# FFN activation quantiser: the round-off and bf16 conversion of all tiles but the last moved from VectorE to GpSimd, with the buffer hand-offs that follow

A Trainium2 kernel in raw Bass, reviewed for correctness before it was run.

## The reference

~~~python
import numpy as np
import jax
import jax.numpy as jnp
def _softmax(x, axis=-1):
    return jax.nn.softmax(x, axis=axis)
def _gelu(x):
    return jax.nn.gelu(x, approximate=True)
def _silu(x):
    return jax.nn.silu(x)
def _sigmoid(x):
    return jax.nn.sigmoid(x)
def _layernorm(x, axis=-1, eps=1e-05):
    m = jnp.mean(x, axis=axis, keepdims=True)
    v = jnp.var(x, axis=axis, keepdims=True)
    return (x - m) / jnp.sqrt(v + eps)
def _scatter_add(tgt, idx, src, axis=0):
    return tgt.at[idx].add(src)
def _segment_sum(src, seg, n):
    return jax.ops.segment_sum(src, seg, n)
kernel_name = 'mk_xattn_ffn_d1_seqx_r4_d64875'
def setup_inputs(seed: int=0):
    np.random.seed(seed)
    _w = jnp.asarray
    def _rec_inputs():
        import jax
        import jax.numpy as jnp
        _rk = jax.random.key(seed)
        x = -0.000125 + 0.9999 * jax.random.normal(jax.random.fold_in(_rk, 1), (8, 256, 512), jnp.float32)
        _lenS = 256 - jax.random.randint(jax.random.fold_in(_rk, 7), (8,), 0, max(1, 256 // 4) + 1, jnp.int32)
        _lenS2 = 256 - jax.random.randint(jax.random.fold_in(_rk, 8), (8,), 0, max(1, 256 // 4) + 1, jnp.int32)
        _ctx_2048P = jax.random.normal(jax.random.fold_in(_rk, 11), (8, 16, 512), jnp.float32)
        _ctx_2048c = jax.random.dirichlet(jax.random.fold_in(_rk, 511), 0.3 * jnp.ones((16,), jnp.float32), (8, 256))
        _ctx_2048t = jnp.einsum('bsk,bkd->bsd', _ctx_2048c, _ctx_2048P)
        _ctx_2048t = _ctx_2048t * jax.lax.rsqrt(jnp.mean(jnp.square(_ctx_2048t)) + 1e-12) * 0.953939
        ctx_2048 = -1.52775e-05 + 0.999936 * (_ctx_2048t + 0.3 * jax.random.normal(jax.random.fold_in(_rk, 611), (8, 256, 512), jnp.float32))
        _validS = jnp.arange(256)[None, :] < _lenS[:, None]
        _validS2 = jnp.arange(256)[None, :] < _lenS2[:, None]
        _causal = jnp.tril(jnp.ones((256, 256), dtype=bool))
        mask_BxS2_ff1 = jnp.where(jnp.ones((8, 256), dtype=bool), 1.0, 0.0).astype(jnp.float32)
        return (x, ctx_2048, mask_BxS2_ff1)
    x, ctx_2048, mask_BxS2_ff1 = _rec_inputs()
    def _L0_xattn_setup():
        import jax, jax.numpy as jnp
        import numpy as np
        H = 512
        NH = 16
        HD = H // NH
        FD = 64
        key = jax.random.key(seed)
        ks = jax.random.split(key, 12)
        B, S = (4, 1024)
        s = 1.0 / np.sqrt(H)
        sf = 1.0 / np.sqrt(HD)
        return {'query': jax.random.normal(ks[0], (B, S, H), jnp.float32), 'key': jax.random.normal(ks[1], (B, S, H), jnp.float32), 'value': jax.random.normal(ks[2], (B, S, H), jnp.float32), 'attention_mask': jnp.ones((B, S), jnp.float32), 'Wq': jax.random.normal(ks[3], (H, H), jnp.float32) * s, 'bq': jnp.zeros((H,), jnp.float32), 'Wk': jax.random.normal(ks[4], (H, H), jnp.float32) * s, 'bk': jnp.zeros((H,), jnp.float32), 'Wv': jax.random.normal(ks[5], (H, H), jnp.float32) * s, 'bv': jnp.zeros((H,), jnp.float32), 'Wqf': jax.random.normal(ks[6], (FD, HD), jnp.float32) * sf, 'Wkf': jax.random.normal(ks[7], (FD, HD), jnp.float32) * sf, 'Wo': jax.random.normal(ks[8], (H, H), jnp.float32) * s, 'bo': jnp.zeros((H,), jnp.float32)}
    _L0_xattn_all = _L0_xattn_setup()
    _L0_xattn_in = {k: v for k, v in _L0_xattn_all.items() if k in ('Wq', 'bq', 'Wk', 'bk', 'Wv', 'bv', 'Wqf', 'Wkf', 'Wo', 'bo')}
    del _L0_xattn_all
    def _L0_ffn_setup():
        import jax, jax.numpy as jnp
        import numpy as np
        EPS = 1e-05
        LN_EPS = 1e-06
        def activation_quant(x):
            scale = 127.0 / jnp.clip(jnp.max(jnp.abs(x), axis=-1, keepdims=True), EPS, None)
            return jnp.clip(jnp.round(x * scale), -128.0, 127.0) / scale
        def weight_quant(w):
            scale = 1.0 / jnp.clip(jnp.mean(jnp.abs(w)), EPS, None)
            return jnp.clip(jnp.round(w * scale), -1.0, 1.0) / scale
        def bit_linear(x, w):
            xq = x + jax.lax.stop_gradient(activation_quant(x) - x)
            wq = w + jax.lax.stop_gradient(weight_quant(w) - w)
            return jnp.einsum('bsh,oh->bso', xq, wq)
        def subln(x, g):
            var = jnp.mean(jnp.square(x), axis=-1, keepdims=True)
            return x * jax.lax.rsqrt(var + LN_EPS) * g
        key = jax.random.key(seed)
        k1, k2, k3, k4 = jax.random.split(key, 4)
        H, I = (512, 2048)
        B, S = (4, 512)
        return {'x': jax.random.normal(k1, (B, S, H), dtype=jnp.float32), 'w_gate': jax.random.normal(k2, (I, H), dtype=jnp.float32) * 0.02, 'w_up': jax.random.normal(k3, (I, H), dtype=jnp.float32) * 0.02, 'w_down': jax.random.normal(k4, (H, I), dtype=jnp.float32) * 0.02, 'subln_weight': jnp.ones((I,), dtype=jnp.float32)}
    _L0_ffn_all = _L0_ffn_setup()
    _L0_ffn_in = {k: v for k, v in _L0_ffn_all.items() if k in ('w_gate', 'w_up', 'w_down', 'subln_weight')}
    del _L0_ffn_all
    return {'x': x, 'ctx_2048': ctx_2048, 'mask_BxS2_ff1': mask_BxS2_ff1, 'L0_xattn_Wq': _L0_xattn_in['Wq'], 'L0_xattn_bq': _L0_xattn_in['bq'], 'L0_xattn_Wk': _L0_xattn_in['Wk'], 'L0_xattn_bk': _L0_xattn_in['bk'], 'L0_xattn_Wv': _L0_xattn_in['Wv'], 'L0_xattn_bv': _L0_xattn_in['bv'], 'L0_xattn_Wqf': _L0_xattn_in['Wqf'], 'L0_xattn_Wkf': _L0_xattn_in['Wkf'], 'L0_xattn_Wo': _L0_xattn_in['Wo'], 'L0_xattn_bo': _L0_xattn_in['bo'], 'L0_ffn_w_gate': _L0_ffn_in['w_gate'], 'L0_ffn_w_up': _L0_ffn_in['w_up'], 'L0_ffn_w_down': _L0_ffn_in['w_down'], 'L0_ffn_subln_weight': _L0_ffn_in['subln_weight']}
def reference(x, ctx_2048, mask_BxS2_ff1, L0_xattn_Wq, L0_xattn_bq, L0_xattn_Wk, L0_xattn_bk, L0_xattn_Wv, L0_xattn_bv, L0_xattn_Wqf, L0_xattn_Wkf, L0_xattn_Wo, L0_xattn_bo, L0_ffn_w_gate, L0_ffn_w_up, L0_ffn_w_down, L0_ffn_subln_weight):
    import jax
    import jax.numpy as jnp
    def _L0_xattn_ref(query, key, value, attention_mask, Wq, bq, Wk, bk, Wv, bv, Wqf, Wkf, Wo, bo):
        import jax, jax.numpy as jnp
        import numpy as np
        H = 512
        NH = 16
        HD = H // NH
        FD = 64
        B, Sq, _ = query.shape
        Sk = key.shape[1]
        def heads(x, W, b, S):
            return (x @ W.T + b).reshape(B, S, NH, HD).transpose(0, 2, 1, 3)
        q = heads(query, Wq, bq, Sq)
        k = heads(key, Wk, bk, Sk)
        v = heads(value, Wv, bv, Sk)
        q_prime = jax.nn.relu(jnp.einsum('bhnd,fd->bhnf', q, Wqf))
        k_prime = jax.nn.relu(jnp.einsum('bhnd,fd->bhnf', k, Wkf))
        k_prime = k_prime * attention_mask[:, None, :, None]
        kv = jnp.einsum('bhnf,bhne->bhfe', k_prime, v)
        qkv = jnp.einsum('bhmf,bhfe->bhme', q_prime, kv)
        k_sum = jnp.sum(k_prime, axis=2)
        qk_sum = jnp.einsum('bhmf,bhf->bhm', q_prime, k_sum)[..., None]
        out = qkv / (qk_sum + 1e-08)
        out = out.transpose(0, 2, 1, 3).reshape(B, Sq, H)
        return out @ Wo.T + bo
    def _L0_ffn_ref(x, w_gate, w_up, w_down, subln_weight):
        import jax, jax.numpy as jnp
        import numpy as np
        EPS = 1e-05
        LN_EPS = 1e-06
        def activation_quant(x):
            scale = 127.0 / jnp.clip(jnp.max(jnp.abs(x), axis=-1, keepdims=True), EPS, None)
            return jnp.clip(jnp.round(x * scale), -128.0, 127.0) / scale
        def weight_quant(w):
            scale = 1.0 / jnp.clip(jnp.mean(jnp.abs(w)), EPS, None)
            return jnp.clip(jnp.round(w * scale), -1.0, 1.0) / scale
        def bit_linear(x, w):
            xq = x + jax.lax.stop_gradient(activation_quant(x) - x)
            wq = w + jax.lax.stop_gradient(weight_quant(w) - w)
            return jnp.einsum('bsh,oh->bso', xq, wq)
        def subln(x, g):
            var = jnp.mean(jnp.square(x), axis=-1, keepdims=True)
            return x * jax.lax.rsqrt(var + LN_EPS) * g
        gate = bit_linear(x, w_gate)
        up = bit_linear(x, w_up)
        activated = up * jnp.square(jax.nn.relu(gate))
        activated = subln(activated, subln_weight)
        return bit_linear(activated, w_down)
    x = x + _L0_xattn_ref(_layernorm(x, axis=-1), ctx_2048, ctx_2048, mask_BxS2_ff1, L0_xattn_Wq, L0_xattn_bq, L0_xattn_Wk, L0_xattn_bk, L0_xattn_Wv, L0_xattn_bv, L0_xattn_Wqf, L0_xattn_Wkf, L0_xattn_Wo, L0_xattn_bo)
    x = x + _L0_ffn_ref(_layernorm(x, axis=-1), L0_ffn_w_gate, L0_ffn_w_up, L0_ffn_w_down, L0_ffn_subln_weight)
    return x
_drawn_inputs = setup_inputs
def setup_inputs(seed=0):
    import zlib
    import numpy as np
    out = dict(_drawn_inputs(seed))
    spreads = {'L0_xattn_bq': (0.0, 0.502),
     'L0_xattn_bk': (0.0, 0.502),
     'L0_xattn_bv': (0.0, 0.1),
     'L0_xattn_bo': (0.0, 0.1),
     'L0_ffn_subln_weight': (1.0, 0.2)}
    factors = {}
    for name, (base, spread) in spreads.items():
        noise = np.random.default_rng([zlib.crc32(name.encode()), seed]).standard_normal(out[name].shape)
        drawn = base * np.exp(spread * noise) if base else spread * noise
        out[name] = jnp.asarray(drawn.astype(out[name].dtype))
    for name, factor in factors.items():
        out[name] = (out[name] * factor).astype(out[name].dtype)
    return out
~~~

## The kernel before

This version passed the check below.

Parts that the change does not touch are left out, as marked.

~~~python
from contextlib import ExitStack
import concourse.bass as bass
from concourse import mybir
F32 = mybir.dt.float32
F16 = mybir.dt.float16
BF16 = mybir.dt.bfloat16
I16 = mybir.dt.int16
I8 = mybir.dt.int8
ALU = mybir.AluOpType
ACT = mybir.ActivationFunctionType
AX_X = mybir.AxisListType.X
RADD = bass.bass_isa.ReduceOp.add
P = 128
B, S, H = 8, 256, 512
NH, HD, FD, FF = 16, 32, 64, 2048
T = B * S
NT = T // P
GT = 4
G = NT // GT
GN = GT * P
BPG = GN // S
TPB = S // P
KC = H // P
PAIRS = NH // 2
FK = FF // P
NC = 3 * KC
ROUND = 1.5 * 2.0 ** 23
CW = FF // 2
NCH = NC * FF // CW
CPM = NCH // 3
KVW = 2 * HD + 2
XT = 3
STATS2_AT = range(2, 8)
LARGEST2_AT, SCALE2_AT, QUANTISE2_AT, CUBES2_AT = 8, 9, (10, 11), 11
NB = FF // 512
PAIRED = 3
EARLY = 12
QUAD = P // HD
W_SCALE = 16.0
F_SCALE = 4.0
KV_DOWN = 2.0 ** -8
DEN_SCALE = W_SCALE * F_SCALE * 4.0
LN_EPS, SUB_EPS, CLIP_EPS, DEN_EPS = 1e-5, 1e-6, 1e-5, 1e-8
def units(text):
    return [(u[0], int(u[1:])) for u in text.split()]
TURNS = [
    units(
        "F0 F1 F2 F3 F4 F5 F6 F7 Q0 Q1 S0 S1 S2 S3 "
        "R0 R1 R2 R3 Q2 Q3 K0 V0 R4 R5 R6 R7 K1 K2 "
        "N0 N1 K3 N2 N3 N4 N5 V1 V2 W0 N6 N7 V3 "),
    units(
        "F0 F1 F2 F3 O0 F4 F5 O1 F6 F7 S0 S1 Q0 Q1 "
# ... lines 53 to 66 left out
LAST_BANKS = {"N0": 4, "N1": 5, "N2": 6, "N3": 7, "N4": 4, "N5": 5, "N6": 6, "N7": 7,
              "O2": 2, "O3": 3, "P0": 6, "P1": 7, "P2": 6, "P3": 7}
ACT_AFTER = [
# ... lines 70 to 136 left out
DVE_AFTER = [
# ... lines 138 to 176 left out
STAGES = {
# ... lines 178 to 182 left out
    "R": "qfT: query features, transposed",
    "N": "numerators and denominators of the attention",
    "O": "output projection",
    "G": "gate and up products of a quarter of an FFN tile",
    "W": "total of a matrix's absolute raw weights, on all partitions",
}
PER = {s: sum(1 for u in TURNS[1] if u[0] == s) for s in STAGES}
OWN = [s for s in STAGES if s != "G"]
# ... lines 191 to 196 left out
def lay_out():
# ... lines 198 to 201 left out
    for o in range(G):
        n = 0
        for at, u in zip(TURNS[o], turn(o)):
            if u[0] in "NS" and u[2] % 2 == 0 and n % 8 == 7:
                n += 1
            first = LAST_BANKS.get(f"{at[0]}{at[1]}", n % 8) if o == G - 1 else n % 8
            if u[0] == "G":
                first = 2 * (u[2] % PAIRED)
            taken = (first, first + 1) if u[0] == "G" else (first,)
            assert u[0] == "G" or held[first][0] != "G"
            bank[u], before[u] = first, [held[k] for k in taken]
# ... lines 213 to 216 left out
BANK, BEFORE = lay_out()
# ... lines 218 to 232 left out
def layer_kernel(nc, x, ctxT, maskT, wqT, wkT, wvT, woT, wqfT, wkfT, bqT, bkT, bv, bo, wffn, sublnw, out):
    with ExitStack() as top:
        def keep(name, shape, dt=F32):
            return top.enter_context(nc.sbuf_tensor(name, shape, dt))
        ps = top.enter_context(nc.psum_tensor("ps", [P, 8, 512], F32))
        xs = keep("xs", [P, NT, H])
        tern = keep("tern", [P, NC, FF], BF16)
        xq = keep("xq", [P, NT, H], I8)
        xmax = keep("xmax", [P, NT])
# ... lines 242 to 246 left out
        xqb_ok = top.enter_context(nc.semaphore("xqb_ok"))
        xqT_in = [top.enter_context(nc.semaphore(f"xqT_in_{k}")) for k in range(XT)]
        ln2 = SecondLN(keep, lambda name: top.enter_context(nc.semaphore(name)), xs, xq, xmax)
        layer(nc, ps, xs, tern, area, ln2, wmean, x, ctxT, maskT, wqT, wkT, wvT, woT, wqfT, wkfT,
              bqT, bkT, bv, bo, wffn, xq, xqb, xqT, xqb_ok, xqT_in, xmax, sublnw, out)
def layer(nc, ps, xs, tern, area, ln2, wmean, x, ctxT, maskT, wqT, wkT, wvT, woT, wqfT, wkfT,
          bqT, bkT, bv, bo, wffn, xq, xqb, xqT, xqb_ok, xqT_in, xmax, sublnw, out):
    with ExitStack() as ctx:
        def sb(name, shape, dt=F32):
            return ctx.enter_context(nc.sbuf_tensor(name, shape, dt))
        def sem(name):
            return ctx.enter_context(nc.semaphore(name))
# ... lines 259 to 308 left out
        RAW = NC * FF // 2 // CW
# ... lines 310 to 365 left out
        SUM_ORDER = ((0, 1, 2, 3, 4, 5, 6, 7), (1, 3, 5, 7, 0, 2, 4, 6), (4, 5, 6, 7, 0, 1, 2, 3))
# ... lines 367 to 372 left out
        HALF = FF // 2
        w32 = w16[:, :, :, :].rearrange("p k c n -> p (k c n)").bitcast(F32)
        subln = w32[:, 0:FF]
        relu = w32[:, 2 * FF:2 * FF + 1024].rearrange("p (k n) -> p k n", k=2)
        square = w32[:, 2 * FF + 1024:3 * FF].bitcast(BF16)
        relu2 = qkT[:, :, :, :].rearrange("p k c n -> p (k c n)").bitcast(F32).rearrange("p (k n) -> p k n", k=R2)
        acts = (w32[:, FF:2 * FF], fh[:, :].bitcast(F32))
        actg = (v16[:, :, :, :, :].rearrange("p k t a n -> p (k t a n)").bitcast(F32)[:, 0:FF], fl[:, :].bitcast(F32))
        aq = [b.rearrange("p k n -> p (k n)").bitcast(BF16) for b in (xn2[:, :, :], o2[:, :, :])]
        aqT = [b.bitcast(BF16).rearrange("p c (k n) -> p (c k) n", n=P) for b in (ctxh[:, :, :], ctxl[:, :, :])]
        res = o32
# ... lines 384 to 396 left out
        cube_ok, sd_ok, qs_ok = sem("cube_ok"), sem("sd_ok"), sem("qs_ok")
        scaled_ok, aq_ok = sem("scaled_ok"), sem("aq_ok")
        D_filled, res_ok = sem("D_filled"), sem("res_ok")
        aqT_in = [sem(f"aqT_in_{k}") for k in range(2)]
        last_aqT_in = [sem(f"last_aqT_in_{h}") for h in range(2)]
        out_done = [sem(f"out_done_{k}") for k in range(2)]
# ... lines 403 to 411 left out
        def down_bank(s):
            return ps[:, 6 + s % 2, :]
        def landed_in(s, ring):
            return 16 * (s // ring + 1)
        block = ctx.enter_context(nc.Block())
        @block.sync
        def _(sp):
# ... lines 419 to 453 left out
            def raw_down_again(k):
                if k < 2:
                    sp.wait_ge(filled["V"], G * GT)
                else:
                    sp.wait_ge(filled["Q"], G * KC)
                sp.dma_start(again[k], wffn[2 * CPM + CPM // 2 + k]).then_inc(again_in[k], 16)
# ... lines 460 to 534 left out
            sp.wait_ge(filled["V"], G * GT)
            sp.dma_start(subln, sublnw.rearrange("(a n) -> a n", a=1).broadcast_to((P, FF))).then_inc(subln_in, 16)
            raw_down_again(0)
            raw_down_again(1)
# ... lines 539 to 547 left out
            for s in range(NT + 3):
# ... lines 549 to 558 left out
                if s == NT:
                    sp.wait_ge(D_filled, s - 2)
                    for h in range(2):
                        sp.wait_ge(aq_ok, s + h)
                        sp.dma_start_transpose(aqT[(s - 1) % 2][:, FK // 2 * h:FK // 2 * h + FK // 2],
                                               aq[(s - 1) % 2][:, HALF * h:HALF * h + HALF])\
                            .then_inc(last_aqT_in[h], 16)
                elif 1 <= s < NT:
                    sp.wait_ge(aq_ok, s)
                    if s >= 3:
                        sp.wait_ge(D_filled, s - 2)
                    sp.dma_start_transpose(aqT[(s - 1) % 2], aq[(s - 1) % 2])\
                        .then_inc(aqT_in[(s - 1) % 2], 16)
            for k in range(2):
                sp.wait_ge(out_done[k], 16 * NT // 2)
        @block.gpsimd
        def _(pool):
            nc.gpsimd.memset(featf, 0.0).then_inc(feat_zero, 1)
            nc.gpsimd.memset(magic[:, 0:1], ROUND).then_inc(magic_ok, 1)
            nc.gpsimd.memset(magic[:, 1:2], -ROUND).then_inc(magic_ok, 1)
            nc.gpsimd.memset(zero[:, :], 0.0).then_inc(magic_ok, 1)
            nc.gpsimd.memset(ones[:, :], 1.0).then_inc(magic_ok, 1)
            nc.gpsimd.memset(eps[:, :], SUB_EPS).then_inc(magic_ok, 1)
            nc.gpsimd.memset(kvf[:, :, :, :], 0.0).then_inc(kv_zero, 1)
            def mask_columns(o):
                if o == G:
                    return
                if o > 0:
                    pool.wait_ge(filled["S"], o * 2 * BPG)
                for m, v in ((maskh, vh), (maskl, vl)):
                    nc.gpsimd.tensor_copy(v[:, :, :, 2 * HD], m[:, o * GT:o * GT + GT].unsqueeze(2)
                                          .broadcast_to((P, GT, PAIRS))).then_inc(mask_cols, 1)
            def context_high(o):
                if o == G:
                    return
                pool.wait_ge(ctx_in[o], 16)
                pool.wait_ge(filled["K"], o * KC)
                pool.wait_ge(filled["V"], o * GT)
                pool.wait_ge(magic_ok, 3)
                nc.gpsimd.tensor_tensor(ctxh[:, 0, :], ctxf[:, 0, :], zero[:, :].broadcast_to((P, GN)), ALU.add)\
                    .then_inc(ctx_high, 1)
                for c in range(1, KC):
                    nc.gpsimd.tensor_scalar(ctxh[:, c, :], ctxf[:, c, :], 1.0, 0.0, ALU.mult, ALU.add)\
                        .then_inc(ctx_high, 1)
            def context_low(o):
                if o == G:
                    return
                for c in range(KC):
                    pool.wait_ge(ctx_high, o * KC + c + 1)
                    nc.gpsimd.tensor_tensor(ctxl[:, c, :], ctxf[:, c, :], ctxh[:, c, :], ALU.subtract)\
                        .then_inc(ctx_split, 1)
            def add_bias(o, t):
                pool.wait_ge(bo_in, 16)
                pool.wait_ge(xn_ok, o * GT + t + 1)
                xt = xs[:, o * GT + t, :]
                nc.gpsimd.tensor_tensor(xt, xt, bob[:, :], ALU.add).then_inc(xb_ok, 1)
            def x_tile(o, t):
                n = o * GT + t
                pool.wait_ge(xn_ok, n + 1)
                if n > 3:
                    pool.wait_ge(xT_in[n % 2], landed(n - 2))
                pool.wait_ge(magic_ok, 3)
                x, both = normed(n), split_x(n)
                nc.gpsimd.tensor_tensor(both[:, 0:H], x, zero[:, :].broadcast_to((P, H)), ALU.add).then_inc(xn_high, 1)
                pool.wait_ge(xn_high, n + 1)
                nc.gpsimd.tensor_tensor(both[:, H:2 * H], x, both[:, 0:H], ALU.subtract).then_inc(xn_split, 1)
            def o_tile(o, t):
                n = o * GT + t
                pool.wait_ge(drained["N"], 2 * n + 2)
                if n > 1:
                    pool.wait_ge(oT_in[n % 2], landed(n - 2))
                else:
                    pool.wait_ge(xT_in[n % 2], landed(GT - 2 + n))
                nc.gpsimd.tensor_tensor(o2[:, n % 2, 0:H], o32[:, n % 2, :], zero[:, :].broadcast_to((P, H)), ALU.add)\
                    .then_inc(o_high, 1)
                pool.wait_ge(o_high, n + 1)
                nc.gpsimd.tensor_tensor(o2[:, n % 2, H:2 * H], o32[:, n % 2, :], o2[:, n % 2, 0:H], ALU.subtract)\
                    .then_inc(o_split, 1)
            def kv_low(o):
                pool.wait_ge(kv_high, o + 1)
                nc.gpsimd.tensor_tensor(kvl[:, :], kvf[:, :], kvh[:, :], ALU.subtract).then_inc(kv_split, 1)
            for t in range(GT):
                x_tile(0, t)
            pool.wait_ge(bias_ok, 4)
            mask_columns(0)
            context_high(1)
            context_low(1)
            mask_columns(1)
            add_bias(0, 0)
            kv_low(0)
            x_tile(1, 0)
            add_bias(0, 1)
            add_bias(0, 2)
            x_tile(1, 1)
            o_tile(0, 0)
            x_tile(1, 2)
            o_tile(0, 1)
            o_tile(0, 2)
            x_tile(1, 3)
            add_bias(0, 3)
            o_tile(0, 3)
            add_bias(1, 0)
            context_high(2)
            context_low(2)
            x_tile(2, 0)
            add_bias(1, 1)
            x_tile(2, 1)
            kv_low(1)
            x_tile(2, 2)
            o_tile(1, 0)
            o_tile(1, 1)
            add_bias(1, 2)
            x_tile(2, 3)
            o_tile(1, 2)
            add_bias(1, 3)
            mask_columns(2)
            o_tile(1, 3)
            context_high(3)
            context_low(3)
            x_tile(3, 0)
            kv_low(2)
            add_bias(2, 0)
            x_tile(3, 1)
            x_tile(3, 2)
            o_tile(2, 0)
            add_bias(2, 1)
            o_tile(2, 1)
            x_tile(3, 3)
            o_tile(2, 2)
            add_bias(2, 2)
            o_tile(2, 3)
            add_bias(2, 3)
            mask_columns(3)
            def subln_quarter(s, c):
                if c == 0 and s + 2 < NT:
                    j = s + 2
                    pool.wait_ge(xqT_in[s % XT], landed_in(s, XT))
                    pool.wait_ge(quantised, j // 2 + 1)
                    nc.gpsimd.tensor_copy(xqb[:, j % 2, :], xq[:, j, :]).then_inc(xqb_ok, 1)
                if s == 0 and c == 0:
                    pool.wait_ge(subln_in, 16)
                    pool.wait_ge(filled["S"], G * 2 * BPG)
                if c == 0 and s > 1:
                    pool.wait_ge(aq_ok, s - 1)
                q = slice(512 * c, 512 * c + 512)
                pool.wait_ge(acts_ok, NB * s + c + 1)
                nc.gpsimd.tensor_tensor(actg[s % 2][:, q], acts[s % 2][:, q], subln[:, q], ALU.mult)\
                    .then_inc(actg_ok, 1)
            pool.wait_ge(quantised, 1)
            for j in range(2):
                nc.gpsimd.tensor_copy(xqb[:, j, :], xq[:, j, :]).then_inc(xqb_ok, 1)
            add_bias(3, 0)
            kv_low(3)
            o_tile(3, 0)
            o_tile(3, 1)
            subln_quarter(0, 0)
            o_tile(3, 2)
            o_tile(3, 3)
            subln_quarter(0, 1)
            add_bias(3, 1)
            subln_quarter(0, 2)
            add_bias(3, 2)
            subln_quarter(0, 3)
            add_bias(3, 3)
            for s in range(1, NT):
                for c in range(NB):
                    subln_quarter(s, c)
        @block.scalar
        def _(act):
            for c in range(KC):
                act.wait_ge(wk_in[c], 16)
                nc.scalar.activation(wh["k"][:, c], wf["k"][:, c], ACT.Copy, scale=W_SCALE).then_inc(wk_high, 1)
                act.wait_ge(ctx0_in[c], 16)
                nc.scalar.activation(ctxh[:, c], ctxf[:, c], ACT.Copy).then_inc(ctx_high, 1)
            def weight(n):
                act.wait_ge(w_in[n], 16)
                nc.scalar.activation(wh[n][:, :, :], wf[n], ACT.Copy, scale=W_SCALE).then_inc(w_high, 1)
            def hi(stage, count, out, in_, func, **kw):
                act.wait_ge(filled[stage], count)
                nc.scalar.activation(out, in_, func, **kw).then_inc(high[stage], 1)
            def hi_k(o, m):
                hi("K", o * KC + m + 1, qkTh[:, m, :], ps[:, BANK["K", o, m], :], ACT.Identity, bias=bqk[:, 0, m:m + 1])
            def hi_v(o, t):
                hi("V", o * GT + t + 1, vh[:, t, :, 0:2 * HD],
                   ps[:, BANK["V", o, t], :].rearrange("p (a e) -> p a e", a=PAIRS),
                   ACT.Copy, scale=masks[:, o * GT + t:o * GT + t + 1])
            def root(var, ready, to, done, count):
                act.wait_ge(ready, count)
                nc.scalar.activation(to[:, :], var[:, :], ACT.Sqrt).then_inc(done, 1)
            def normalise(o, t):
                n = o * GT + t
                act.wait_ge(rstd_ok, o + 1)
                if n > 2:
                    act.wait_ge(xn_split, n if n > GT - 1 else 1)
                nc.scalar.activation(normed(n), xs[:, n, :], ACT.Identity, bias=shift[:, t:t + 1],
                                     scale=rstd[:, t:t + 1]).then_inc(xn_ok, 1)
# ... lines 755 to 771 left out
            def weigh(m, n):
                slot, uses = raw_place(m, SUM_ORDER[m][n])
                if m == 0 and n == 0:
                    act.wait_ge(w_low, 1)
                act.wait_ge(raw_in[slot], 16 * uses)
# ... lines 777 to 793 left out
            def extra(o, what, at):
                if what == "kvh":
# ... lines 796 to 798 left out
                    nc.scalar.activation(kvh[:, :], kvf[:, :], ACT.Copy).then_inc(kv_high, 1)
                if what == "wo" and o == 0:
                    weight("o")
                if what == "weigh" and o < 3:
                    weigh(o, at)
                if what == "root1" and o + 1 < G:
                    root(lnv, ln_var, sd, ln_sd, o + 2)
                if what == "norm" and o + 1 < G:
                    normalise(o + 1, at)
                if what == "root2" and o > 0:
                    root(ln2.var, ln2.var_ok, ln2.sd, ln2.sd_ok, o)
                if what == "chunk" and o > 0:
                    chunk((o - 1) * CPM + at)
            def quarter(s, c):
# ... lines 813 to 833 left out
            def scaled(s):
                act.wait_ge(qs_ok, s + 1)
                width = FF if s < NT - 1 else HALF
                for at in range(0, FF, width):
                    part = actg[s % 2][:, at:at + width]
                    nc.scalar.activation(part, part, ACT.Identity, bias=magic[:, 0:1], scale=qs[:, s:s + 1])\
                        .then_inc(scaled_ok, 1)
            def step(s, c):
                quarter(s, c)
                if c == 0 and s > 0:
                    squares(s - 1)
                    root_of_sum(s - 1)
                if c == 2 and s > 0:
                    scaled(s - 1)
                if c == 3 and s == LARGEST2_AT:
                    root(ln2.var, ln2.var_ok, ln2.sd, ln2.sd_ok, G)
            for o in range(G):
                for at, (stage, g, i) in zip(TURNS[o], turn(o)):
                    if stage in "FQRKV":
# ... lines 853 to 863 left out
                        elif stage == "R":
                            act.wait_ge(filled["S"], g * 2 * BPG + (2 if i < QUAD else 4))
                            hi("R", g * PAIRS + i + 1, qf[0][:, i, :], acc, ACT.Relu)
                        elif stage == "K":
                            act.wait_ge(filled["R"], o * PAIRS + (i // 2 + 1) * QUAD)
                            hi_k(g, i)
                        elif stage == "V":
                            act.wait_ge(filled["S"], o * 2 * BPG + (2 if i < TPB else 4))
                            hi_v(g, i)
                    elif stage == "G":
                        step(*divmod(i, NB))
                    for what, *n in ACT_AFTER[o].get(at, ()):
                        extra(o, what, n[0] if n else None)
            for u in range(EARLY, NB * NT):
                step(*divmod(u, NB))
# ... lines 879 to 882 left out
        def _(dve):
# ... lines 884 to 890 left out
            def weight(n, count):
                dve.wait_ge(w_high, count)
                nc.vector.scalar_tensor_tensor(out=wl[n][:, :, :], in0=wf[n], scalar=W_SCALE,
                                               in1=wh[n][:, :, :], op0=ALU.mult, op1=ALU.subtract)\
                    .then_inc(w_low, 1)
            def low(stage, count, out, in0, in1, scalar, op0):
                dve.wait_ge(high[stage], count)
                nc.vector.scalar_tensor_tensor(out=out, in0=in0, scalar=scalar, in1=in1, op0=op0,
                                               op1=ALU.subtract).then_inc(drained[stage], 1)
            def low_k(o, m):
                low("K", o * KC + m + 1, qkTl[:, m, :], ps[:, BANK["K", o, m], :], qkTh[:, m, :], bqk[:, 0, m:m + 1],
                    ALU.add)
            def low_v(o, t):
                low("V", o * GT + t + 1, vl[:, t, :, 0:2 * HD],
                    ps[:, BANK["V", o, t], :].rearrange("p (a e) -> p a e", a=PAIRS),
                    vh[:, t, :, 0:2 * HD], masks[:, o * GT + t:o * GT + t + 1], ALU.mult)
# ... lines 907 to 943 left out
            def sums(o, b):
# ... lines 945 to 949 left out
                kv = kvf[:, b]
                halves = [(slice(64 * s, 64 * s + 64), slice(HD * s, HD * s + HD)) for s in range(2)]
                for r, e in halves:
                    ins = nc.vector.tensor_tensor(kv[r, :, e], bvb[r], acc[r, :, 2 * HD:2 * HD + 1]
# ... lines 954 to 980 left out
            def weight_scale(m):
                dve.wait_ge(filled["W"], m + 1)
                link(nc.vector.reduce_sum(wmean[:, m:m + 1], ps[:, BANK["W", m, 0], 0:CPM], AX_X))
                link(nc.vector.tensor_scalar(wmean[:, m:m + 1], wmean[:, m:m + 1], 1.0 / (H * FF), CLIP_EPS,
                                             ALU.mult, ALU.max))
                nc.vector.reciprocal(winv[:, m:m + 1], wmean[:, m:m + 1]).then_inc(winv_ok, 1)
            def extra(o, what, n):
                if what == "wo" and o == 0:
                    weight("o", 2)
                if o < G - 1:
# ... lines 991 to 994 left out
                if o > 0:
# ... lines 996 to 998 left out
                        first_scales()
                    if what == "cubes2":
                        dve.drain()
                        cubes(slice(NT - 2 * GT, NT - GT))
                    if what == "large2":
                        ln2.largest(nc, dve, link)
                    if what == "scale2":
                        ln2.scale(nc, dve, link, 0, o - 1)
                    if what == "quant2":
                        ln2.quantise(nc, 0, o - 1, (2 * n, 2 * n + 1)).then_inc(quantised, 1)
            def cubes(c):
                flink(nc.vector.tensor_tensor(cube[:, c], xmax[:, c], xmax[:, c], ALU.mult))
                flink(nc.vector.tensor_tensor(cube[:, c], cube[:, c], xmax[:, c], ALU.mult))
                flink(nc.vector.tensor_scalar(cube[:, c], cube[:, c], k3[:, 0:1], None, ALU.mult))
                flink(nc.vector.tensor_tensor(cube2[:, c], cube[:, c], cube[:, c], ALU.mult))
                i = nc.vector.tensor_scalar(cube2[:, c], cube2[:, c], 1.0 / FF, None, ALU.mult)
                i.then_inc(cube_ok, 1)
            def multiply(s, c):
                u = NB * s + c
                dve.wait_ge(relu2_ok, u + 1)
                dve.wait_ge(U_filled, u + 1)
                nc.vector.tensor_tensor(acts[s % 2][:, 512 * c:512 * c + 512], relu2[:, u % R2, :],
                                        up_bank(u), ALU.mult).then_inc(acts_ok, 1)
            def largest(s, h):
                dve.wait_ge(actg_ok, NB * s + 2 * h + 2)
                return nc.vector.tensor_reduce(amax[:, s, h:h + 1],
                                               actg[s % 2][:, HALF * h:HALF * h + HALF], AX_X,
                                               ALU.max, apply_absolute_value=True)
            def quantiser(s):
                col = slice(s, s + 1)
                flink(largest(s, 1))
                flink(nc.vector.scalar_tensor_tensor(out=mx[:, :], in0=amax[:, s, 0:1], scalar=amax[:, s, 1:2],
                                                    in1=cube[:, col], op0=ALU.max, op1=ALU.mult))
                dve.wait_ge(sd_ok, s + 1)
                flink(nc.vector.scalar_tensor_tensor(out=top[:, col], in0=fsd[:, col], scalar=CLIP_EPS,
                                                    in1=mx[:, :], op0=ALU.mult, op1=ALU.max))
                flink(nc.vector.reciprocal(inv[:, :], top[:, col]))
                nc.vector.tensor_scalar(qs[:, col], inv[:, :], 127.0, cube[:, col], ALU.mult, ALU.mult)\
                    .then_inc(qs_ok, 1)
            def result_scales(pair):
                flink(nc.vector.tensor_tensor(var[:, :], ssq[:, pair], cube2[:, pair], ALU.mult))
                flink(nc.vector.tensor_scalar(var[:, :], var[:, :], SUB_EPS, None, ALU.add))
                newton(nc, flink, fsd[:, pair], var, nt, frstd)
                flink(nc.vector.scalar_tensor_tensor(out=dq[:, pair], in0=frstd[:, :], scalar=down_scale[:, 0:1],
                                                    in1=top[:, pair], op0=ALU.mult, op1=ALU.mult))
            def whole(s):
                if s > 1:
                    dve.wait_ge(aqT_in[s % 2], landed_in(s - 2, 2))
                width = FF if s < NT - 1 else HALF
                for h in range(FF // width):
                    dve.wait_ge(scaled_ok, s + h + 1)
                    part = slice(width * h, width * h + width)
                    nc.vector.tensor_scalar(aq[s % 2][:, part], actg[s % 2][:, part], ROUND, None, ALU.subtract)\
                        .then_inc(aq_ok, 1)
            def result(s):
                dve.wait_ge(D_filled, s + 1)
                if s > 1:
                    dve.wait_ge(out_done[s % 2], landed_in(s - 2, 2))
                nc.vector.scalar_tensor_tensor(out=res[:, s % 2, :], in0=down_bank(s), scalar=dq[:, s:s + 1],
                                               in1=xs[:, s, :], op0=ALU.mult, op1=ALU.add).then_inc(res_ok, 1)
            def last_group(s):
                if s in STATS2_AT:
                    for n in (2 * STATS2_AT.index(s), 2 * STATS2_AT.index(s) + 1):
                        ln2.statistic(nc, G - 1, *divmod(n, 3))
                if s == LARGEST2_AT:
                    ln2.largest(nc, dve, flink)
                if s == SCALE2_AT:
                    ln2.scale(nc, dve, flink, 0, G - 1)
                if s in QUANTISE2_AT:
                    half = 2 * QUANTISE2_AT.index(s)
                    ln2.quantise(nc, 0, G - 1, (half, half + 1)).then_inc(quantised, 1)
                if s == CUBES2_AT:
                    cubes(slice(NT - GT, NT))
            def first_scales():
                flink(nc.vector.tensor_tensor(k3[:, :], wmean[:, 0:1], wmean[:, 0:1], ALU.mult))
                flink(nc.vector.tensor_scalar(k3[:, :], k3[:, :], wmean[:, 1:2], 127.0 ** -3, ALU.mult, ALU.mult))
                nc.vector.tensor_scalar(down_scale[:, :], wmean[:, 2:3], 1.0 / 127.0, None, ALU.mult)
                cubes(slice(0, NT - 2 * GT))
            def step(s, c):
                if s < NT:
                    multiply(s, c)
                if c == 0:
                    if 1 <= s <= NT:
                        quantiser(s - 1)
                    if s == NT:
                        whole(s - 1)
                    if s >= 3:
                        result(s - 3)
                    last_group(s)
                if c == 2:
                    if s in range(2, NT + 1, 2):
                        result_scales(slice(s - 2, s))
                    if 1 <= s < NT:
                        whole(s - 1)
                if c == 3 and s < NT:
                    largest(s, 0)
            for o in range(G):
                for at, (stage, g, i) in zip(TURNS[o], turn(o)):
                    acc = ps[:, BANK[stage, g, i], :]
                    if stage == "F":
                        t, h = divmod(i, 2)
                        parts = [k[:, t].rearrange("p (j h n) -> p j h n", j=2, h=2)[:, :, h] for k in kf]
                        low("F", g * 2 * GT + i + 1, parts[1], acc.rearrange("p (j n) -> p j n", j=2), parts[0],
                            0.0, ALU.max)
                    elif stage == "Q":
                        low("Q", g * KC + i + 1, qkTl[:, i, :], acc, qkTh[:, i, :], bqk[:, 1, i:i + 1], ALU.add)
                    elif stage == "S" and i % 2 == 1:
                        sums(g, i // 2)
                    elif stage == "R":
                        low("R", g * PAIRS + i + 1, qf[1][:, i, :], acc, qf[0][:, i, :], 0.0, ALU.max)
                    elif stage == "K":
                        low_k(g, i)
                    elif stage == "V":
                        low_v(g, i)
                    elif stage == "N" and i % 2 == 1:
                        divided(g, i // 2)
                    elif stage == "O":
                        added(g, i)
                    elif stage == "W":
                        weight_scale(g)
                    elif stage == "G":
                        step(*divmod(i, NB))
                    for what, *n in DVE_AFTER[o].get(at, ()):
                        extra(o, what, n[0] if n else None)
            for s in range(EARLY // NB, NT + 3):
                for c in range(NB):
                    step(s, c)
        @block.tensor
        def _(pe):
            def products(acc, pairs, first=True, last=True):
                for n, (a, b) in enumerate(pairs):
                    mm = nc.tensor.matmul(acc, a, b, start=first and n == 0, stop=last and n == len(pairs) - 1)
                return mm
            def split(a, b):
                return [(a[0], b[0]), (a[0], b[1]), (a[1], b[0])]
            def channels_first(n, src, c, m):
                return split([w[:, c, m * P:(m + 1) * P] for w in (wh[n], wl[n])], [s[:, c, :] for s in src])
            def tokens_first(n, src, c, t):
                return split([s[:, c, t * P:(t + 1) * P] for s in src], [w[:, c, :] for w in (wh[n], wl[n])])
            def bank_free(stage, o, i):
                for before, group, index in BEFORE[stage, o, i]:
                    pe.wait_ge(winv_ok if before == "W" else drained[before], group * PER[before] + index + 1)
            def key_features(o, t):
                for h in range(2):
# ... lines 1143 to 1146 left out
                for c in range(KC):
                    for n, (k, f) in enumerate(terms):
                        for h in range(2):
                            rows = slice(64 * h, 64 * h + 64)
                            acc = ps[:, BANK["F", o, 2 * t + h], :].rearrange("p (j r k f) -> p j k r f", j=2, r=2, k=2)
                            mm = nc.tensor.matmul(acc[:, c // 2, c % 2], k[rows, c, t * P:(t + 1) * P],
                                                  f[rows, 0, P * h:P * h + P], start=(n == 0),
                                                  stop=(n == len(terms) - 1))
                            if n == len(terms) - 1 and c == KC - 1:
                                mm.then_inc(filled["F"], 1)
            def query_features(o, j):
# ... lines 1158 to 1161 left out
                for n, (f, q) in enumerate(terms):
                    for k in range(2):
                        for r in range(QUAD):
                            rows = slice(HD * r, HD * r + HD)
                            mm = nc.tensor.matmul(ps[FD * k:FD * k + FD, BANK["R", o, QUAD * j + r], :],
                                                  f[rows, 1, FD * r:FD * r + FD], q[rows, 2 * j + k, :],
                                                  start=(n == 0), stop=(n == len(terms) - 1))
                            if n == len(terms) - 1 and k == 1:
                                mm.then_inc(filled["R"], 1)
            def gate_up(s, c):
                u = NB * s + c
                pe.wait_ge(xqT_in[s % XT], landed_in(s, XT))
                pe.wait_ge(signed, 2 * CPM)
                if u < PAIRED:
# ... lines 1176 to 1184 left out
            def down(s):
                if s < NT - 1:
                    pe.wait_ge(aqT_in[s % 2], landed_in(s, 2))
                if s >= 2:
                    pe.wait_ge(res_ok, s - 1)
                else:
                    pe.wait_ge(signed, NCH)
                    pe.wait_ge(drained["O"], G * GT)
                for k in range(FK):
                    if s == NT - 1 and k % (FK // 2) == 0:
                        pe.wait_ge(last_aqT_in[k // (FK // 2)], 16)
                    mm = nc.tensor.matmul(down_bank(s), aqT[s % 2][:, k, :], down_w[:, k, :],
# ... lines 1197 to 1278 left out
class SecondLN:
# ... lines 1280 to 1294 left out
    def statistic(self, nc, g, t, j):
        tile = self.xs[:, g * GT + t, :]
        if j == 0:
            nc.vector.bn_stats(self.stats[:, t, :], tile)
        else:
            nc.vector.tensor_reduce(self.ends[:, j - 1, t:t + 1], tile, AX_X, (ALU.max, ALU.min)[j - 1])
    def largest(self, nc, dve, link):
# ... lines 1302 to 1328 left out
def kernel(**inputs):
# ... lines 1330 to 1335 left out
    def blocks(w):
        return w.reshape(KC, P, FF // CW, CW).transpose(0, 2, 1, 3).reshape(CPM, P, CW)
    def paired(w):
        return w.reshape(2, 2, QUAD, HD, -1).transpose(0, 2, 1, 3, 4).reshape(H, -1)
    down = a["w_down"].T.reshape(KC, FK // KC, P, H).transpose(0, 2, 1, 3).reshape(KC * P, FF)
    arrays = {
        "x": a["x"].reshape(T, H),
# ... lines 1343 to 1352 left out
    aps = {k: nc.dram_tensor(f"in_{k}", v.shape, F32, kind="ExternalInput").ap() for k, v in arrays.items()}
    out = nc.dram_tensor("out", (T, H), F32, kind="ExternalOutput").ap()
# ... lines 1355 to 1358 left out
~~~

## The change

The change takes one full-width pass per FFN tile off the busy VectorE. ScalarE already leaves `value * qs + 1.5 * 2**23` in `actg`, so the rounded integer sits in the low 16 bits of each fp32 word. GpSimd can therefore read those halves as int16 and convert them to bf16, with no subtraction. The last tile stays on VectorE in two halves to keep the tail short, and the wait that guarded GpSimd's reuse of `actg` gives way to GpSimd's own program order.

~~~diff
--- before.py
+++ after.py
@@ -3,8 +3,9 @@
 from concourse import mybir
 F32 = mybir.dt.float32
 F16 = mybir.dt.float16
 BF16 = mybir.dt.bfloat16
+I16 = mybir.dt.int16
 I16 = mybir.dt.int16
 I8 = mybir.dt.int8
 ALU = mybir.AluOpType
 ACT = mybir.ActivationFunctionType
@@ -688,8 +689,14 @@
             add_bias(2, 2)
             o_tile(2, 3)
             add_bias(2, 3)
             mask_columns(3)
+            def whole(s):
+                pool.wait_ge(scaled_ok, s + 1)
+                if s > 1:
+                    pool.wait_ge(aqT_in[s % 2], landed_in(s - 2, 2))
+                low = actg[s % 2].bitcast(I16).rearrange("p (n k) -> p n k", k=2)[:, :, 0]
+                nc.gpsimd.tensor_copy(aq[s % 2], low).then_inc(aq_ok, 1)
             def subln_quarter(s, c):
                 if c == 0 and s + 2 < NT:
                     j = s + 2
                     pool.wait_ge(xqT_in[s % XT], landed_in(s, XT))
@@ -697,14 +704,14 @@
                     nc.gpsimd.tensor_copy(xqb[:, j % 2, :], xq[:, j, :]).then_inc(xqb_ok, 1)
                 if s == 0 and c == 0:
                     pool.wait_ge(subln_in, 16)
                     pool.wait_ge(filled["S"], G * 2 * BPG)
-                if c == 0 and s > 1:
-                    pool.wait_ge(aq_ok, s - 1)
                 q = slice(512 * c, 512 * c + 512)
                 pool.wait_ge(acts_ok, NB * s + c + 1)
                 nc.gpsimd.tensor_tensor(actg[s % 2][:, q], acts[s % 2][:, q], subln[:, q], ALU.mult)\
                     .then_inc(actg_ok, 1)
+                if c == 1 and s > 0:
+                    whole(s - 1)
             pool.wait_ge(quantised, 1)
             for j in range(2):
                 nc.gpsimd.tensor_copy(xqb[:, j, :], xq[:, j, :]).then_inc(xqb_ok, 1)
             add_bias(3, 0)
@@ -1040,15 +1047,14 @@
                 flink(nc.vector.tensor_scalar(var[:, :], var[:, :], SUB_EPS, None, ALU.add))
                 newton(nc, flink, fsd[:, pair], var, nt, frstd)
                 flink(nc.vector.scalar_tensor_tensor(out=dq[:, pair], in0=frstd[:, :], scalar=down_scale[:, 0:1],
                                                     in1=top[:, pair], op0=ALU.mult, op1=ALU.mult))
-            def whole(s):
-                if s > 1:
-                    dve.wait_ge(aqT_in[s % 2], landed_in(s - 2, 2))
-                width = FF if s < NT - 1 else HALF
-                for h in range(FF // width):
+            def whole_last():
+                s = NT - 1
+                dve.wait_ge(aqT_in[s % 2], landed_in(s - 2, 2))
+                for h in range(2):
                     dve.wait_ge(scaled_ok, s + h + 1)
-                    part = slice(width * h, width * h + width)
+                    part = slice(HALF * h, HALF * h + HALF)
                     nc.vector.tensor_scalar(aq[s % 2][:, part], actg[s % 2][:, part], ROUND, None, ALU.subtract)\
                         .then_inc(aq_ok, 1)
             def result(s):
                 dve.wait_ge(D_filled, s + 1)
@@ -1080,17 +1086,15 @@
                 if c == 0:
                     if 1 <= s <= NT:
                         quantiser(s - 1)
                     if s == NT:
-                        whole(s - 1)
+                        whole_last()
                     if s >= 3:
                         result(s - 3)
                     last_group(s)
                 if c == 2:
                     if s in range(2, NT + 1, 2):
                         result_scales(slice(s - 2, s))
-                    if 1 <= s < NT:
-                        whole(s - 1)
                 if c == 3 and s < NT:
                     largest(s, 0)
             for o in range(G):
                 for at, (stage, g, i) in zip(TURNS[o], turn(o)):
~~~

## The check

The check is the build for the chip, then a run in the instruction-level simulator with its race detector on. The run must end, and the outputs must be finite and agree with the reference within bounds. The ways it can end:

A. it passes
B. a data race: two accesses to the same memory (SBUF, PSUM or DRAM) that nothing orders, a PSUM bank conflict among them
C. a semaphore race: a wait that different increments can meet, or an increment or clear that is not ordered with a wait and can change what the wait sees
D. deadlock or hang: instructions wait on each other for ever, whether the build finds the cycle, the simulator stops, or the run times out
E. NaN or inf turns up in an output or on the way
F. wrong values: finite, but they differ from the reference by more than the check allows
G. a read of memory that was never written or still holds another tile's data, or an access out of bounds
H. the build refuses the kernel: no space, an operand or instruction that the hardware rules do not allow, or a check of the builder such as low-precision accumulation
I. the chip stops the program with an error

## The review, before the run

**Numerics of the int16 view.** ROUND is 0x4B400000 and one ulp there is 1, so integer n is stored as 0x4B400000 + n. For n = -1 the word is 0x4B3FFFFF and its low half is 0xFFFF, which is -1 as int16. All |n| ≤ 127 fit and are exact in bf16. Index 0 of `k=2` is the low half in little-endian order. The values match the old `- ROUND`.

**Shapes and legality.** `actg[s % 2]` has FF fp32 columns, so the I16 view has 2·FF and the strided slice has FF, matching `aq[s % 2]`. Slicing and then bitcasting to a narrower type already happens in `square`. GpSimd already converts int8 to bf16 for `xqb`. Everything is in SBUF, and the second `I16` line is harmless.

**`aq_ok` counts.** GpSimd calls `whole(0)` to `whole(14)`, giving 15 increments, and `whole_last` adds two, giving 17. SP waits for s = 1..15, then 16 and 17.

Two engines now raise this semaphore, so an early VectorE increment could satisfy SP's wait for 15. `whole_last` needs `scaled_ok >= 16`, which needs `qs_ok` from `quantiser(15)`. That needs `actg_ok >= 64`, raised by GpSimd's quarter (15,3), which follows `whole(14)` in its queue. The increments are ordered.

**`scaled_ok` and `aqT_in`.** ScalarE raises `scaled_ok` once per tile for 0..14 and twice for tile 15. GpSimd waits for at most 15, and VectorE waits for 16 and 17. `whole(14)` waits for 16·7 on `aqT_in[0]`, after tiles 0, 2, …, 12. `whole_last` waits for 16·7 on `aqT_in[1]`, after tiles 1, 3, …, 13. Each is reachable, and no two transposes share a semaphore in flight.

**Deadlock.** GpSimd now blocks after quarter (s,1) until `scaled(s-1)`, which ScalarE issues after `quarter(s, 2)`.
- `scaled(s-1)` needs `quantiser(s-1)`, at VectorE step (s,0). That needs GpSimd only through (s-1,3).
- VectorE's `largest(s, 0)` needs (s,1), whose `actg_ok` increment precedes the new block.
- (s,2) and (s,3) are first needed by `quantiser(s)` in step (s+1,0).
- `xqb` tile s+2 is copied at (s,0), before the block.
- All `add_bias`, `kv_low` and `o_tile` calls precede tile 1.

No cycle appears.

**First use of `aq`.** `aq[0]` lies on `xn2` and `aq[1]` on `o2`, which SP's transposes read. `whole(0)` and `whole(1)` follow `scaled_ok`, hence ScalarE's gate quarters u = 6 and 10, hence TensorE's program order. In TensorE's last turn Q0 to Q3 come before G6, and P0 to P3 come before G10. TensorE has consumed those transposes by those quarters. The old VectorE path relied on the same point.

**Reuse of `actg`, the least trusted place.** The removed `pool.wait_ge(aq_ok, s - 1)` kept `subln_quarter(s, 0)` from overwriting a tile still being read.
- ScalarE's in-place write and VectorE's maxima are covered by the `scaled_ok` wait in `whole(s-2)`.
- The read by `whole(s-2)` itself is on GpSimd, issued after quarter (s-1,1). The overwrite follows two later GpSimd quarters.
- `acts_ok` for (s,0) does not visibly carry that read's completion, since `largest(s-1, 0)` waits only for (s-1,1).

This is a write after a read on one in-order queue. The Trainium skill's GPSIMD Engine Reference warns about an instruction reading partitions a different core has just written. Here each core reads and later overwrites its own 16 partitions, so the order holds. A detector that wanted a semaphore even for this would object.

**Other VectorE uses.** Dropping `whole` there removes waits on `scaled_ok` and `aqT_in`. `multiply` reuses `acts` under `sd_ok` and `actg_ok`, and `qs` has one column per tile. `result` rests on `D_filled` and `out_done`. None needed the dropped waits.

Chances: A 0.79, B 0.08, C 0.03, D 0.03, E 0.01, F 0.03, G 0.01, H 0.015, I 0.005.

Forecast: A

## The result

The version failed with a data race.

~~~text
RaceCondition: Single-core race (core 0)
WRITE(v16) without proper synchronization with prior op READ(v16) which is Pool instruction #139, but this WRITE is only synchronized with Pool instructions through #138.
Prior Instruction I-713 :  PL TensorCopy wait:S[scaled_ok]>=1 out=[dt.bfloat16@xn2_set:[[2048, 128], [1, 2048]]] in=[dt.int16@v16_set:[[4224, 128], [2, 2048]]]  update:S[aq_ok]++1
Current Instruction I-722 :  PL TensorTensor wait:S[acts_ok]>=9 out=[dt.float32@v16_set:[[2112, 128], [1, 512]]] in=[dt.float32@w16_set+2048:[[8192, 128], [1, 512]], dt.float32@w16_set:[[8192, 128], [1, 512]]] op=AluOpType.mult  update:S[actg_ok]++1
~~~

## The repair

A later version passed the same check. Against the failing version:

~~~diff
--- before.py
+++ after.py
@@ -699,18 +699,20 @@
             def subln_quarter(s, c):
                 if c == 0 and s + 2 < NT:
                     j = s + 2
                     pool.wait_ge(xqT_in[s % XT], landed_in(s, XT))
                     pool.wait_ge(quantised, j // 2 + 1)
                     nc.gpsimd.tensor_copy(xqb[:, j % 2, :], xq[:, j, :]).then_inc(xqb_ok, 1)
                 if s == 0 and c == 0:
                     pool.wait_ge(subln_in, 16)
                     pool.wait_ge(filled["S"], G * 2 * BPG)
+                if c == 0 and s > 1:
+                    pool.wait_ge(aq_ok, s - 1)
                 q = slice(512 * c, 512 * c + 512)
                 pool.wait_ge(acts_ok, NB * s + c + 1)
                 nc.gpsimd.tensor_tensor(actg[s % 2][:, q], acts[s % 2][:, q], subln[:, q], ALU.mult)\
                     .then_inc(actg_ok, 1)
                 if c == 1 and s > 0:
                     whole(s - 1)
             pool.wait_ge(quantised, 1)
             for j in range(2):
                 nc.gpsimd.tensor_copy(xqb[:, j, :], xq[:, j, :]).then_inc(xqb_ok, 1)
~~~

## Why

**The two instructions.** The reader in the message waits on `S[scaled_ok]>=1` and copies int16 to bf16 on Pool. `whole(s)` waits for `scaled_ok` at `s + 1`, so this is `whole(0)`, reading the low half of all 2048 words of `actg[0]`, which lies in `v16`.

The writer waits on `S[acts_ok]>=9`. `subln_quarter` waits for `NB * s + c + 1` with NB = 4, so this is quarter (2, 0), writing columns 0 to 511 of `actg[2 % 2]`, the same buffer. It is a write after a read, with both accesses on GpSimd.

**What should have ordered them.** The change removed `pool.wait_ge(aq_ok, s - 1)` and relied on the order of GpSimd's own queue. The detector does not accept queue order on this engine for these two accesses, so an order that it does count, such as a chain of semaphores, was needed.

In Pool order the code runs quarter (1, 1), `whole(0)`, (1, 2), (1, 3), the `xqb` copy for tile 4, then (2, 0). In the printed code no path from the waits in between to the end of `whole(0)` is visible; parts of SP, ScalarE and TensorE are left out, and for those the message is the evidence:

- `acts_ok >= 9` is met by `multiply(2, 0)` on VectorE. Before that, VectorE's last wait on GpSimd's products is `largest(1, 0)` in step (1, 3), for `NB * 1 + 0 + 2` = 6. The sixth `actg_ok` increment is quarter (1, 1), the Pool compute instruction just before `whole(0)`.
- `quantiser(1)`, which waits for 8, comes after `multiply(2, 0)` in the same step. Quarters (1, 2) and (1, 3) follow `whole(0)` in the queue, but VectorE has not yet waited for the completion of either when it raises `acts_ok` to 9.
- `aq_ok` from `whole(0)` goes to SP's transpose, then to `down(0)`, then to `result(0)` in step (3, 0), which comes after `multiply(2, 0)` on VectorE.

This agrees with "only synchronized with Pool instructions through #138", one short of the read at #139. The (1, 1) multiply sits directly before `whole(0)`, so it fits #138. The absolute numbers do not follow from the printed Pool code alone.

**The repair.** One pair of lines returns: `if c == 0 and s > 1:` with `pool.wait_ge(aq_ok, s - 1)`. The increment number `s - 1` on `aq_ok` is the completion of `whole(s - 2)`, the last reader of `actg[s % 2]`. For s = 2 the wait is for 1, which is exactly the read in the message. One wait at c = 0 covers the other three quarters of the tile.

VectorE's two increments cannot meet it. The largest wait is 14, and `whole_last` raises `aq_ok` only after `whole(14)` has been issued. It adds no deadlock, because `whole(s - 2)` is issued two Pool quarters earlier and needs nothing later. The wait is on the completion of the read itself, so it supplies the missing order, and the version with it passed.

The int16 view, the second `I16` line, the split of `aq_ok` between two engines and `whole_last` have nothing to do with the race. They are unchanged in the passing version.

**Not settled.** The tool stopped at s = 2. In the printed VectorE and GpSimd code the same gap appears at every s from 2 to 15, but lines of SP and TensorE that might close it at a later s are left out, and no later s was reported. Nothing shows whether the simulated values were altered.

## On a chip

Probably only the checker objects. The Trainium skill's page "GPSIMD Engine Reference" says that each core serves its own 16 partitions and starts the next instruction when it has finished its share of the last. Both access patterns here cover the same 128 partitions, so each core would overwrite only what it had itself read; no measurement of a write after a read of this kind is given.

## The review in hindsight

The review found the exact place, called it the least trusted, and still chose A with 0.08 for B. It even wrote that "`acts_ok` for (s,0) does not visibly carry that read's completion, since `largest(s-1, 0)` waits only for (s-1,1)". That is the tool's "through #138".

The sentences on one in-order queue and on each core's own partitions are not themselves wrong. What went wrong was to rest the forecast on "so the order holds": that argued about the chip, while the check was the race detector. The review named the doubt but still took it as likely that the detector accepts Pool queue order.

The code gave signs against this. GpSimd waits on its own semaphores between dependent instructions: `pool.wait_ge(xn_high, n + 1)`, `pool.wait_ge(o_high, n + 1)` and `pool.wait_ge(ctx_high, o * KC + c + 1)`. Those are reads after writes.

For a write after a read, `o_tile` overwrites `o2` behind `oT_in` (`xT_in` for the first two tiles), which follows another engine's use of the finished tile. The new `actg` hand-off was the exception, and "A detector that wanted a semaphore even for this would object" was the verdict itself.

## What to carry to other kernels

When a pass moves onto the engine that also refills its buffer, do not drop the semaphore between the two because they now share a queue: on GpSimd the race detector asked for a wait even for a write after a read. Follow the semaphores back from the overwriting instruction and see whether they reach the completion of the last reader, not just the instruction before it. If the moved instruction still raises the old semaphore with the same counts, the old wait may keep its meaning; check that no other engine's increment can meet it early and that it closes no cycle.
